# A change to a kernel

A Trainium2 kernel in Tile for eight cores. Each change is traced through the code before it is run; then its result is given, and at the end why.

## The inputs

From the reference program:

~~~python
kernel_name = 'mk_flamingo_gated_d1_seqx_r8_9386bf'
~~~

The reference program's inputs, by name, type and shape, before any split over the cores:

~~~text
x: bfloat16 [64, 64, 256]
ctx_1024: bfloat16 [64, 64, 128]
g_xattn: bfloat16 [1]
g_ffn: bfloat16 [1]
L0_xattn_Wq: bfloat16 [256, 256]
L0_xattn_bq: bfloat16 [256]
L0_xattn_Wk: bfloat16 [128, 256]
L0_xattn_bk: bfloat16 [256]
L0_xattn_Wv: bfloat16 [128, 256]
L0_xattn_bv: bfloat16 [256]
L0_xattn_Wkv_dca: bfloat16 [128, 512]
L0_xattn_bkv_dca: bfloat16 [512]
L0_xattn_qn_w: bfloat16 [16]
L0_xattn_qn_b: bfloat16 [16]
L0_xattn_kn_w: bfloat16 [16]
L0_xattn_kn_b: bfloat16 [16]
L0_xattn_kn_dca_w: bfloat16 [16]
L0_xattn_kn_dca_b: bfloat16 [16]
L0_xattn_Wo: bfloat16 [256, 256]
L0_xattn_bo: bfloat16 [256]
L0_ffn_gate_weight: bfloat16 [8, 256]
L0_ffn_w_gate: bfloat16 [8, 176, 256]
L0_ffn_w_up: bfloat16 [8, 176, 256]
L0_ffn_w_down: bfloat16 [8, 256, 176]
L0_ffn_sw_gate: bfloat16 [352, 256]
L0_ffn_sw_up: bfloat16 [352, 256]
L0_ffn_sw_down: bfloat16 [256, 352]
~~~

## The kernel

This version passes the check below.

~~~python
import numpy as np
import ml_dtypes
from concourse import mybir
BF = mybir.dt.bfloat16
F32 = mybir.dt.float32
I32 = mybir.dt.int32
ACT = mybir.ActivationFunctionType
OP = mybir.AluOpType
AX = mybir.AxisListType
CORES = ("core_a", "core_b", "hbm")
WSZ = 880 + 512
def input_shard_spec():
    return {
        "x": (CORES, None, None),
        "ctx_1024": (CORES, None, None),
        "L0_ffn_w_gate": (CORES, None, None),
        "L0_ffn_w_up": (CORES, None, None),
        "L0_ffn_w_down": (CORES, None, None),
        "L0_ffn_sw_gate": (CORES, None),
        "L0_ffn_sw_up": (CORES, None),
        "L0_ffn_sw_down": (None, CORES),
    }
def _bf(a):
    return np.ascontiguousarray(a.astype(np.float32)).astype(ml_dtypes.bfloat16)
def _consts():
    ident = np.eye(128)
    j = np.arange(128) % 64
    ind = np.zeros((128, 128))
    ind[0] = j < 48
    ind[1] = j >= 48
    ones = np.zeros((128, 128))
    ones[0] = 1.0
    mask = np.stack([j < 48, j >= 48], 1).astype(np.float32)
    p = np.arange(128)
    tab = np.zeros((128, 10))
    tab[:, 0], tab[:, 1] = 1.0, 0.25
    for par in range(2):
        on = ((p // 16) % 2 == par).astype(np.float32)
        for i, sc in enumerate([4.0, 1.0, 4.0, 1.0]):
            tab[:, 2 + 4 * par + i] = sc * on
    pack = np.concatenate([ind, ones, mask, tab], 1)
    neg = np.zeros((2, 16, 2, 16, 2, 64))
    keys = np.arange(64)
    for ih in range(2):
        for jj in range(16):
            for w in range(2):
                neg[ih, jj, w, jj, ih, (keys >= 48) == (w == 1)] = -1.0
    return _bf(ident), _bf(pack), _bf(neg.reshape(64, 2048))
def kernel(tc, ins, outs):
    nc = tc.nc
    out = outs[0]
    x, ctx = ins["x"], ins["ctx_1024"]
    W = {k[3:]: v for k, v in ins.items() if k.startswith("L0_")}
    c_id, c_pk, c_ng = _consts()
    d_id = nc.inline_tensor(c_id, name="kident")
    d_pk = nc.inline_tensor(c_pk, name="kpack")
    d_ng = nc.inline_tensor(c_ng, name="kneg")
    cw_dram = nc.dram_tensor("cw_scratch", [2, 2048], BF)
    with (
        tc.sbuf_pool(name="wp", bufs=1) as wp,
        tc.sbuf_pool(name="ap", bufs=1) as ap,
        tc.sbuf_pool(name="sp", bufs=2) as sp,
        tc.psum_pool(name="pm", bufs=1) as pm,
    ):
        def a2():
            return pm.tile([128, 2, 512], F32, name="a2", tag="a2", bufs=3)
        def tpt():
            return pm.tile([128, 1024], BF, name="tp", tag="tp", bufs=1)
        def tpf():
            return pm.tile([128, 512], F32, name="tpf", tag="tp", bufs=1)
        def act_():
            return pm.tile([128, 1024], BF, name="ac", tag="ac", bufs=1)
        def acf():
            return pm.tile([128, 512], F32, name="acf", tag="ac", bufs=1)
        x_sb = ap.tile([128, 4, 256], BF, name="x_sb")
        xr = x[:, :, :].rearrange("(t b) s d -> (b s) t d", b=2)
        c_sb = ap.tile([128, 4, 128], BF, name="c_sb")
        identt = wp.tile([128, 128], BF, name="ident")
        ident = identt[:]
        wkv = wp.tile([128, 2, 512], BF, name="wkv")
        wq = wp.tile([128, 2, 256], BF, name="wq")
        pk = wp.tile([128, 268], BF, name="pk")
        ind, ones, maskc = pk[:, 0:128], pk[:, 128:256], pk[:, 256:258]
        loads = tc.manual_schedule(engines={mybir.EngineType.Pool, mybir.EngineType.SP})
        loads.__enter__()
        nc.sync.dma_start(out=x_sb[:, 0:2, :], in_=xr[:, 0:2, :])
        nc.scalar.dma_start(out=c_sb[:], in_=ctx[:, :, :].rearrange("(t b) s d -> (b s) t d", b=2))
        nc.gpsimd.dma_start(out=identt[:], in_=d_id[:, :])
        nc.sync.dma_start(out=wkv[:, 0, 0:256], in_=W["xattn_Wk"][:, :])
        nc.scalar.dma_start(out=wkv[:, 1, :], in_=W["xattn_Wkv_dca"][:, :])
        nc.sync.dma_start(out=wkv[:, 0, 256:512], in_=W["xattn_Wv"][:, :])
        nc.scalar.dma_start(out=wq[:], in_=W["xattn_Wq"][:, :].rearrange("(k p) n -> p k n", p=128))
        nc.scalar.preload_act_table_set("natural_log_exp_and_others")
        nc.sync.dma_start(out=x_sb[:, 2:4, :], in_=xr[:, 2:4, :])
        warm = wp.tile([128, 512], BF, name="warm")
        nc.vector.memset(warm[:], 0.0)
        eps_ln = wp.tile([128, 1], F32, name="eps_ln")
        nc.vector.memset(eps_ln[:], 1e-5)
        eps_hd = wp.tile([128, 1], F32, name="eps_hd")
        nc.vector.memset(eps_hd[:], 16e-6)
        ball = wp.tile([128, 16, 3, 16], BF, name="ball")
        nc.vector.memset(ball[:], 0.0)
        bo = wp.tile([128, 256], BF, name="bo")
        nc.vector.memset(bo[:], 0.0)
        ctxm = ap.tile([128, 2, 8, 64], BF, name="ctxm")
        nc.vector.memset(ctxm[:], 0.0)
        nc.gpsimd.dma_start(out=ball[0:1, 0:8, 1:3, :], in_=W["xattn_bk"][:].rearrange("(o h t d) -> o h t d", o=1, h=8, t=2))
        nc.gpsimd.dma_start(out=ball[0:1, 8:16, 1:3, :], in_=W["xattn_bv"][:].rearrange("(o h t d) -> o h t d", o=1, h=8, t=2))
        bd = W["xattn_bkv_dca"][:].rearrange("(o t h d) -> o t h d", o=1, t=2, h=16)
        nc.gpsimd.dma_start(out=ball[1:2, :, 1, :], in_=bd[:, 0, :, :])
        nc.gpsimd.dma_start(out=ball[0:1, :, 0, :], in_=W["xattn_bq"][:].rearrange("(o h d) -> o h d", o=1, h=16))
        nc.gpsimd.dma_start(out=pk[:], in_=d_pk[:, :])
        nc.gpsimd.dma_start(out=ball[1:2, :, 2, :], in_=bd[:, 1, :, :])
        raw = wp.tile([128, 6], BF, name="raw")
        for i, n in enumerate(["qn_w", "qn_b", "kn_w", "kn_b", "kn_dca_w", "kn_dca_b"]):
            (nc.sync if i < 3 else nc.gpsimd).dma_start(out=raw[:, i:i + 1], in_=W["xattn_" + n][:].partition_broadcast(8))
        lnc = wp.tile([128, 10], F32, name="lnc")
        wn1 = wp.tile([128, 2, 256], BF, name="wn1")
        wn2 = wp.tile([92, 2, 256], BF, name="wn2")
        for m, (a, b) in enumerate([("w_gate", "sw_gate"), ("w_up", "sw_up")]):
            nc.sync.dma_start(out=wn1[:, m, :], in_=W["ffn_" + a][0, 0:128, :])
            nc.sync.dma_start(out=wn2[0:48, m, :], in_=W["ffn_" + a][0, 128:176, :])
            nc.sync.dma_start(out=wn2[48:92, m, :], in_=W["ffn_" + b][:, :])
        wdn = wp.tile([128, 2, 220], BF, name="wdn")
        nc.sync.dma_start(out=wdn[:, :, 0:176], in_=W["ffn_w_down"][0, :, :].rearrange("(k p) f -> p k f", p=128))
        nc.sync.dma_start(out=wdn[:, :, 176:220], in_=W["ffn_sw_down"][:, :].rearrange("(k p) f -> p k f", p=128))
        gw = wp.tile([8, 256], BF, name="gw")
        nc.sync.dma_start(out=gw[:], in_=W["ffn_gate_weight"][:, :])
        wo = wp.tile([128, 2, 256], BF, name="wo")
        for c in range(2):
            nc.sync.dma_start(out=wo[64 * c:64 * c + 64, :, :], in_=W["xattn_Wo"][128 * c:128 * c + 128, :].rearrange("(k p) n -> p k n", p=64))
        negsel = wp.tile([64, 2048], BF, name="negsel")
        nc.gpsimd.dma_start(out=negsel[:], in_=d_ng[:, :])
        gb = wp.tile([128, 2], BF, name="gb")
        nc.gpsimd.dma_start(out=gb[:, 0:1], in_=ins["g_xattn"][:].partition_broadcast(128))
        nc.gpsimd.dma_start(out=gb[:, 1:2], in_=ins["g_ffn"][:].partition_broadcast(128))
        nc.gpsimd.dma_start(out=bo[0:1, :], in_=W["xattn_bo"][:].rearrange("(o n) -> o n", o=1))
        maxT = ap.tile([64, 4, 64], BF, name="maxT")
        vaug = ap.tile([128, 8, 8, 34], BF, name="vaug")
        mkf = wp.tile([128, 2], F32, name="mkf")
        for i in range(2):
            nc.gpsimd.tensor_copy(
                out=vaug[:, :, :, 32 + i].rearrange("p b h -> p (b h)").unsqueeze(2),
                in_=maskc[:, i:i + 1].unsqueeze(1).broadcast_to([128, 64, 1]),
            )
        loads.__exit__(None, None, None)
        xnT = ap.tile([128, 2, 512], BF, name="xnT")
        kblk = ap.tile([128, 2, 2, 4, 2, 64], BF, name="kblk")
        qT = ap.tile([128, 2, 512], BF, name="qT")
        wkc = wp.tile([128, 2, 256], BF, name="wkc")
        wqc = wp.tile([128, 2, 256], BF, name="wqc")
        bcs = wp.tile([128, 16, 2], F32, name="bcs")
        bc = wp.tile([128, 16, 2, 16], BF, name="bc")
        tg = wp.tile([128, 2], F32, name="tg")
        mine_w = ap.tile([128, WSZ], BF, name="mine_w")
        every_w = ap.tile([128, 8, WSZ], BF, name="every_w")
        gwT = wp.tile([128, 2, 8], BF, name="gwT")
        hs = {}
        def center(dst, src, n):
            c = sp.tile([128, 32], F32, name="cs", tag="cs")
            nc.vector.tensor_reduce(out=c[:, 0:n], in_=src, axis=AX.X, op=OP.add)
            nc.vector.scalar_tensor_tensor(
                out=dst, in0=c[:, 0:n].unsqueeze(2).broadcast_to([128, n, 16]), scalar=-1.0 / 16,
                in1=src, op0=OP.mult, op1=OP.add,
            )
        def ln_stats1(src, t, mv):
            st = sp.tile([128, 6], F32, name="st", tag="st")
            nc.vector.bn_stats(out=st[:], in_=src[:, t, :])
            nc.vector.bn_aggr(out=mv[:, t % 2, :], in_=st[:])
        def warm_up():
            w = pm.tile([128, 2, 512], F32, name="wps", tag="a2", bufs=3)
            for i in range(8):
                nc.tensor.matmul(w[:, 0, :], lhsT=warm[:, 0:128], rhs=warm[:], start=True, stop=True)
            hs["slotA"] = w
        def xs(h):
            mv = sp.tile([128, 2, 2], F32, name="mv", tag="mv")
            for i in range(2):
                ln_stats1(x_sb, 2 * h + i, mv)
            hs["mv", h] = mv
        def xr(h):
            rs = sp.tile([128, 2], F32, name="rs", tag="rs")
            nc.scalar.activation(out=rs[:], in_=hs["mv", h][:, :, 1], func=ACT.Ln, bias=eps_ln[:])
            nc.scalar.activation(out=rs[:], in_=rs[:], func=ACT.Exp, scale=-0.5)
            hs["rs", h] = rs
        def xn(h):
            mv, rs = hs["mv", h], hs["rs", h]
            hs["xnp", h] = ps = act_()
            for i in range(2):
                t = sp.tile([128, 256], BF, name="xn", tag="xn")
                nc.vector.tensor_scalar(out=t[:], in0=x_sb[:, 2 * h + i, :], scalar1=mv[:, i, 0:1], scalar2=rs[:, i:i + 1], op0=OP.subtract, op1=OP.mult)
                for k in range(2):
                    nc.tensor.transpose(ps[:, k * 256 + i * 128:k * 256 + (i + 1) * 128], t[:, k * 128:(k + 1) * 128], ident)
        def xe(h):
            nc.scalar.copy(out=xnT[:, :, h * 256:(h + 1) * 256], in_=hs["xnp", h][:, 0:512].rearrange("p (k n) -> p k n", k=2))
        def ct():
            hs["cps"] = cps = tpt()
            for t in range(4):
                nc.tensor.transpose(cps[:, t * 128:(t + 1) * 128], c_sb[:, t, :], ident)
        def ce():
            cv = hs["cps"][:, 0:512].rearrange("p (b s) -> p b s", s=64)
            nc.scalar.copy(out=ctxm[:, 0, :, 0:48], in_=cv[:, :, 0:48])
            nc.scalar.copy(out=ctxm[:, 1, :, 48:64], in_=cv[:, :, 48:64])
        def ck():
            center(wkc[:, 0, :].rearrange("p (h d) -> p h d", d=16), wkv[:, 0, :].rearrange("p (h t d) -> p h t d", t=2, d=16)[:, :, 0, :], 16)
            center(wkc[:, 1, :].rearrange("p (h d) -> p h d", d=16), wkv[:, 1, 0:256].rearrange("p (h d) -> p h d", d=16), 16)
        def cq():
            center(wqc[:].rearrange("p k (h d) -> p (k h) d", d=16), wq[:].rearrange("p k (h d) -> p (k h) d", d=16), 32)
        def cb(j):
            nc.vector.tensor_reduce(out=bcs[:, :, j], in_=ball[:, :, j, :], axis=AX.X, op=OP.add)
            nc.vector.scalar_tensor_tensor(
                out=bc[:, :, j, :], in0=bcs[:, :, j:j + 1].broadcast_to([128, 16, 16]),
                scalar=-1.0 / 16, in1=ball[:, :, j, :], op0=OP.mult, op1=OP.add,
            )
        def lnc_cols():
            nc.vector.tensor_tensor(out=lnc[:, 0:6], in0=raw[:], in1=pk[:, 258:264], op=OP.mult)
            nc.vector.tensor_tensor(out=lnc[:, 6:10], in0=raw[:, 2:6], in1=pk[:, 264:268], op=OP.mult)
        def kp(h):
            if h:
                hs["slotB"] = a2()
            ps = hs["k", h] = hs["slotB" if h else "slotA"][:, 0, :]
            for i in range(2):
                o = ps[:, i * 256:(i + 1) * 256]
                b0 = 4 * h + 2 * i
                for w in range(2):
                    nc.tensor.matmul(o, lhsT=ctxm[:, w, b0:b0 + 2, :].rearrange("p b s -> p (b s)"), rhs=wkc[:, w, :], start=(w == 0), stop=False)
                nc.tensor.matmul(o, lhsT=ind, rhs=bc[:, :, 1, :], start=False, stop=True)
        def qp(h):
            ps = hs["q", h] = hs["slotB" if h else "slotA"][:, 1, :]
            for i in range(2):
                t = 2 * h + i
                o = ps[:, i * 256:(i + 1) * 256]
                for k in range(2):
                    nc.tensor.matmul(o, lhsT=xnT[:, k, t * 128:(t + 1) * 128], rhs=wqc[:, k, :], start=(k == 0), stop=False)
                nc.tensor.matmul(o, lhsT=ones, rhs=bc[:, :, 0, :], start=False, stop=True)
        def sq(w, h):
            hs["sq", w, h] = t = sp.tile([128, 512], BF, name="sq", tag="sq" + w)
            nc.scalar.activation(out=t[:], in_=hs[w, h], func=ACT.Square)
        def red(w, h):
            hs["ss", w, h] = t = sp.tile([128, 32], F32, name="ss", tag="ss" + w)
            nc.vector.tensor_reduce(out=t[:], in_=hs["sq", w, h][:].rearrange("p (h d) -> p h d", d=16), axis=AX.X, op=OP.add)
        def rt(w, h):
            hs["rr", w, h] = t = sp.tile([128, 32], F32, name="rr", tag="rr" + w)
            nc.scalar.activation(out=t[:], in_=hs["ss", w, h][:], func=ACT.Ln, bias=eps_hd[:])
            nc.scalar.activation(out=t[:], in_=t[:], func=ACT.Exp, scale=-0.5)
        def mu(w, h):
            hs["nt", w, h] = t = sp.tile([128, 512], BF, name="nt", tag="nt" + w)
            nc.vector.tensor_tensor(
                out=t[:].rearrange("p (h d) -> p h d", d=16), in0=hs[w, h].rearrange("p (h d) -> p h d", d=16),
                in1=hs["rr", w, h][:].unsqueeze(2).broadcast_to([128, 32, 16]), op=OP.mult,
            )
        def tr(w, h):
            hs["T", w, h] = tp = tpt() if w == "k" else act_()
            nt = hs["nt", w, h]
            for i in range(2):
                for c in range(2):
                    nc.tensor.transpose(tp[:, c * 256 + i * 128:c * 256 + (i + 1) * 128], nt[:, i * 256 + c * 128:i * 256 + (c + 1) * 128], ident)
        def ke(h):
            v = hs["T", "k", h][:, 0:512].rearrange("p (c b s) -> p (c b) s", c=2, b=4)
            for par in range(2):
                o = kblk[:, h, :, :, par, :].rearrange("p c b s -> p (c b) s")
                for w, (s0, s1) in enumerate([(0, 48), (48, 64)]):
                    j = 2 + 4 * par + 2 * w
                    if par or h:
                        nc.scalar.activation(out=o[:, :, s0:s1], in_=v[:, :, s0:s1], func=ACT.Identity, scale=lnc[:, j:j + 1], bias=lnc[:, j + 1:j + 2])
                    else:
                        nc.vector.tensor_scalar(out=o[:, :, s0:s1], in0=v[:, :, s0:s1], scalar1=lnc[:, j:j + 1], scalar2=lnc[:, j + 1:j + 2], op0=OP.mult, op1=OP.add)
        def qe(h):
            nc.scalar.activation(
                out=qT[:, :, h * 256:(h + 1) * 256], in_=hs["T", "q", h][:, 0:512].rearrange("p (c n) -> p c n", c=2),
                func=ACT.Identity, scale=lnc[:, 0:1], bias=lnc[:, 1:2],
            )
        def mk_():
            nc.vector.tensor_copy(out=mkf[:], in_=maskc)
        def vp(g):
            hs["v", g] = ps = tpf() if g else acf()
            for bl in range(4):
                b = 4 * g + bl
                for ih in range(2):
                    o = ps[64 * ih:64 * ih + 64, bl * 128:(bl + 1) * 128]
                    vm = wkv[:, 0, :].rearrange("p (c r m t d) -> p c r m t d", c=2, r=2, t=2, d=16)[:, :, ih, :, 1, :]
                    vd = wkv[:, 1, 256:512].rearrange("p (c r m) -> p c r m", c=2, r=2)[:, :, ih, :]
                    vbi = ball[:].rearrange("p (c r m) t d -> p c r m t d", c=2, r=2)[:, :, ih, :, 2, :]
                    nc.tensor.matmul(o, lhsT=ctxm[:, 0, b, :], rhs=vm, start=True, stop=False)
                    nc.tensor.matmul(o, lhsT=ctxm[:, 1, b, :], rhs=vd, start=False, stop=False)
                    nc.tensor.matmul(o, lhsT=ind[:, 0:64], rhs=vbi, start=False, stop=True)
        def ve(g):
            for w in range(2):
                nc.scalar.activation(
                    out=vaug[:, 4 * g:4 * g + 4, :, 16 * w:16 * w + 16].rearrange("p b h d -> p (b h) d"),
                    in_=hs["v", g][:].rearrange("p (h d) -> p h d", d=16), func=ACT.Copy, scale=mkf[:, w:w + 1],
                )
        def wt():
            nc.gpsimd.memset(mine_w[64:128, 1136:1392], 0.0)
            tp = act_()
            for m in range(2):
                for k in range(2):
                    o = (2 * m + k) * 220
                    nc.tensor.transpose(tp[:, o:o + 128], wn1[:, m, k * 128:(k + 1) * 128], ident)
                    nc.tensor.transpose(tp[:, o + 128:o + 220], wn2[:, m, k * 128:(k + 1) * 128], ident[0:92, 0:92])
            nc.scalar.copy(out=mine_w[:, 0:880], in_=tp[:, 0:880])
            tp = tpt()
            for k in range(2):
                nc.tensor.transpose(tp[:, k * 128:(k + 1) * 128], wdn[:, k, 0:128], ident)
                nc.tensor.transpose(tp[0:92, 256 + k * 128:256 + (k + 1) * 128], wdn[:, k, 128:220], ident)
            for k in range(2):
                nc.tensor.transpose(tp[:, 512 + k * 8:512 + k * 8 + 8], gw[:, k * 128:(k + 1) * 128], ident[0:8, 0:8])
            nc.scalar.copy(out=mine_w[:, 880:1136], in_=tp[:, 0:256])
            nc.scalar.copy(out=mine_w[0:92, 1136:1392], in_=tp[0:92, 256:512])
            nc.scalar.copy(out=gwT[:], in_=tp[:, 512:528].rearrange("p (k e) -> p k e", k=2))
            with tc.collective(replica_groups=[list(range(8))], shared_outs=[every_w[:]], sems=1) as cc:
                (recv,) = cc.sems
                cc.remote_dma_broadcast_einops(every_w[:], mine_w[:], remote_sem=recv, repeat="R p f -> S p R f")
                cc.wait_inc(recv, 16, acquire=[every_w[:]])
        def tgu():
            nc.scalar.activation(out=tg[:], in_=gb[:], func=ACT.Exp, scale=2.0)
            nc.vector.tensor_scalar(out=tg[:], in0=tg[:], scalar1=1.0, scalar2=None, op0=OP.add)
            nc.vector.reciprocal(out=tg[:], in_=tg[:])
            nc.vector.tensor_scalar(out=tg[:], in0=tg[:], scalar1=-2.0, scalar2=1.0, op0=OP.mult, op1=OP.add)
        ctxT = ap.tile([128, 2, 512], BF, name="ctxT")
        last_exp = []
        x1 = ap.tile([128, 4, 256], F32, name="x1")
        sts = [dict() for _ in range(4)]
        def S(t):
            st = sts[t]
            h = t // 2
            s = a2()
            for c in range(2):
                for bb in range(2):
                    for i in range(4):
                        b, ih, im = 2 * t + bb, i // 2, i % 2
                        nc.tensor.matmul(
                            s[64 * ih:64 * ih + 64, im, c * 256 + bb * 128:c * 256 + bb * 128 + 128], lhsT=qT[32 * i:32 * i + 32, c, b * 64:(b + 1) * 64],
                            rhs=kblk[32 * i:32 * i + 32, h, c, b % 4, :, :].rearrange("p i s -> p (i s)"), start=True, stop=True,
                        )
            st["s"] = st["sn"] = s
        def Ma(t):
            st = sts[t]
            s = st["s"]
            mx = sp.tile([128, 16, 2], BF, name="mx", tag="mx")
            s3 = s[:].rearrange("p c (h s) -> p (c h) s", s=64)
            nc.vector.tensor_reduce(out=mx[:, :, 0], in_=s3[:, :, 0:48], axis=AX.X, op=OP.max)
            st["mx"], st["s3"] = mx, s3
        def Mb(t):
            st = sts[t]
            nc.vector.tensor_reduce(out=st["mx"][:, :, 1], in_=st["s3"][:, :, 48:64], axis=AX.X, op=OP.max)
        def P(t):
            st = sts[t]
            h = t // 2
            s = a2()
            sv = s[:].rearrange("p m (c r b q) -> p m c r b q", c=2, r=2, b=2)
            for c in range(2):
                for bb in range(2):
                    for par in range(2):
                        for i in range(4):
                            b, ih, im = 2 * t + bb, i // 2, i % 2
                            nc.tensor.matmul(
                                sv[64 * ih:64 * ih + 64, im, c, par, bb, :], lhsT=kblk[32 * i:32 * i + 32, h, c, b % 4, par, :],
                                rhs=qT[32 * i:32 * i + 32, c, b * 64:(b + 1) * 64], start=(c + bb + par == 0), stop=False, skip_group_check=True,
                            )
            st["sT"] = s
        def MTt(t):
            st = sts[t]
            tp = st["sn"][0:32, 0, 0:64].bitcast(BF)
            nc.tensor.transpose(tp[0:32, 0:128], st["mx"][:].rearrange("p h w -> p (h w)"), ident)
            st["mt"] = tp
        def MTc(t):
            tp = sts[t]["mt"]
            for ih in range(2):
                nc.vector.tensor_copy(out=maxT[32 * ih:32 * ih + 32, t, :], in_=tp[0:32, 64 * ih:64 * ih + 64])
        def MTs(t):
            st = sts[t]
            s = st["sT"]
            sv = s[:].rearrange("p m (c r b q) -> p m c r b q", c=2, r=2, b=2)
            for j in range(16):
                im, c, bb, par = j // 8, (j // 4) % 2, (j // 2) % 2, j % 2
                nc.tensor.matmul(
                    sv[:, im, c, par, bb, :], lhsT=negsel[:, j * 128:(j + 1) * 128],
                    rhs=maxT[:, t, :], start=False, stop=(j % 8 == 7), skip_group_check=True,
                )
            st["sT"] = s
        def E(t):
            st = sts[t]
            s = st["sT"]
            pT = sp.tile([128, 2, 2, 2, 2, 64], BF, name="pT", tag="pT")
            for m in range(2):
                last_exp.append(nc.scalar.activation(out=pT[:, m, :, :, :, :].rearrange("p c r b q -> p (c r b q)"), in_=s[:, m, :], func=ACT.Exp))
            st["p"] = pT
        def V(t):
            st = sts[t]
            pT = st["p"]
            s = a2()
            for hh in range(8):
                c, im, par = hh // 4, (hh // 2) % 2, hh % 2
                for bb in range(2):
                    for ih in range(2):
                        nc.tensor.matmul(
                            s[64 * bb:64 * bb + 64, ih, hh * 34:hh * 34 + 34],
                            lhsT=pT[64 * ih:64 * ih + 64, im, c, par, bb, :],
                            rhs=vaug[64 * ih:64 * ih + 64, 2 * t + bb, hh, :], start=True, stop=True,
                        )
            st["v"] = s
        def N(t):
            st = sts[t]
            s = st["v"]
            v = s[:, :, 0:272].rearrange("p r (h n) -> p r h n", n=34)
            rc = sp.tile([128, 2, 8, 2], F32, name="rc", tag="rc")
            nc.vector.reciprocal(out=rc[:], in_=v[:, :, :, 32:34])
            cn = sp.tile([128, 2, 2, 8, 16], BF, name="cn", tag="cn")
            for w in range(2):
                nc.vector.tensor_tensor(
                    out=cn[:, w, :, :, :], in0=v[:, :, :, 16 * w:16 * w + 16],
                    in1=rc[:, :, :, w:w + 1].broadcast_to([128, 2, 8, 16]), op=OP.mult,
                )
            st["cn"] = cn
        def Oa(t):
            st = sts[t]
            cn = st["cn"]
            s = acf()
            for k in range(2):
                for w in range(2):
                    nc.tensor.matmul(s[:, k * 128:(k + 1) * 128], lhsT=cn[:, w, k, :, :].rearrange("p a b -> p (a b)"), rhs=ident, start=(w == 0), stop=(w == 1))
            nc.scalar.copy(out=ctxT[:, :, t * 128:(t + 1) * 128], in_=s[:, 0:256].rearrange("p (k n) -> p k n", k=2))
            st["o"] = s
        def Ob(t):
            s = sts[t]["o"]
            nc.tensor.matmul(s[:, 256:512], lhsT=ones, rhs=bo[:], start=True, stop=False)
            for k in range(2):
                nc.tensor.matmul(s[:, 256:512], lhsT=ctxT[:, k, t * 128:(t + 1) * 128], rhs=wo[:, k, :], start=False, stop=(k == 1))
        def Oc(t):
            s = sts[t]["o"]
            nc.vector.scalar_tensor_tensor(out=x1[:, t, :], in0=s[:, 256:512], scalar=tg[:, 0:1], in1=x_sb[:, t, :], op0=OP.mult, op1=OP.add)
        x2T = ap.tile([128, 2, 512], BF, name="x2T")
        xlT = ap.tile([128, 2, 512], BF, name="xlT")
        cwb = ap.tile([128, 2, 8, 256], BF, name="cwb")
        def rsqrt_newton(r, v, eps):
            vh = sp.tile([128, 2], F32, name="vh", tag="vh")
            ve = sp.tile([128, 2], F32, name="ve", tag="ve")
            t = sp.tile([128, 2], F32, name="nt_", tag="nt_")
            nc.vector.tensor_scalar(out=ve[:], in0=v, scalar1=eps, scalar2=None, op0=OP.add)
            nc.vector.tensor_scalar(out=vh[:], in0=ve[:], scalar1=-0.5, scalar2=None, op0=OP.mult)
            nc.vector.tensor_scalar(out=r.bitcast(I32), in0=ve[:].bitcast(I32), scalar1=1, scalar2=None, op0=OP.arith_shift_right)
            nc.vector.tensor_scalar(out=r.bitcast(I32), in0=r.bitcast(I32), scalar1=-1, scalar2=0x5F3759DF, op0=OP.mult, op1=OP.add)
            for _ in range(3):
                nc.vector.tensor_tensor(out=t[:], in0=r, in1=r, op=OP.mult)
                nc.vector.tensor_tensor(out=t[:], in0=t[:], in1=vh[:], op=OP.mult)
                nc.vector.scalar_tensor_tensor(out=r, in0=t[:], scalar=1.5, in1=r, op0=OP.add, op1=OP.mult)
        def la(h):
            mv = sp.tile([128, 2, 2], F32, name="mv2", tag="mv2")
            for i in range(2):
                ln_stats1(x1, 2 * h + i, mv)
            rs = sp.tile([128, 2], F32, name="rs2", tag="rs2")
            if h == 0:
                nc.scalar.activation(out=rs[:], in_=mv[:, :, 1], func=ACT.Ln, bias=eps_ln[:])
                last_exp.append(nc.scalar.activation(out=rs[:], in_=rs[:], func=ACT.Exp, scale=-0.5))
            else:
                rsqrt_newton(rs[:], mv[:, :, 1], 1e-5)
            nm = sp.tile([128, 2], F32, name="nm", tag="nm")
            nc.vector.scalar_tensor_tensor(out=nm[:], in0=mv[:, :, 0], scalar=-1.0, in1=rs[:], op0=OP.mult, op1=OP.mult)
            hs["l", h] = mv, rs, nm
        def lb(h):
            mv, rs, nm = hs["l", h]
            hs["lp", h] = ps = tpt()
            xh = sp.tile([128, 2, 256], BF, name="xh", tag="xh")
            xf = sp.tile([128, 2, 256], F32, name="xf", tag="xf")
            xl = sp.tile([128, 2, 256], BF, name="xl", tag="xl")
            for i in range(2):
                t = 2 * h + i
                nc.vector.tensor_scalar(out=xh[:, i, :], in0=x1[:, t, :], scalar1=mv[:, i, 0:1], scalar2=rs[:, i:i + 1], op0=OP.subtract, op1=OP.mult)
                for k in range(2):
                    nc.tensor.transpose(ps[:, k * 256 + i * 128:k * 256 + (i + 1) * 128], xh[:, i, k * 128:(k + 1) * 128], ident)
                nc.scalar.activation(out=xf[:, i, :], in_=x1[:, t, :], func=ACT.Identity, scale=rs[:, i:i + 1], bias=nm[:, i:i + 1])
                nc.gpsimd.tensor_tensor(out=xl[:, i, :], in0=xf[:, i, :], in1=xh[:, i, :], op=OP.subtract)
            hs["xl", h] = xl
        def lc(h):
            ps, xl = hs["lp", h], hs["xl", h]
            nc.vector.tensor_copy(out=x2T[:, :, h * 256:(h + 1) * 256], in_=ps[:, 0:512].rearrange("p (k n) -> p k n", k=2))
        def ld(h):
            xl = hs["xl", h]
            pl = tpt()
            for i in range(2):
                for k in range(2):
                    nc.tensor.transpose(pl[:, k * 256 + i * 128:k * 256 + (i + 1) * 128], xl[:, i, k * 128:(k + 1) * 128], ident)
            nc.scalar.copy(out=xlT[:, :, h * 256:(h + 1) * 256], in_=pl[:, 0:512].rearrange("p (k n) -> p k n", k=2))
        def route(h):
            lg = tpf()
            for i in range(2):
                t = 2 * h + i
                n = 0
                for src in (x2T, xlT):
                    for k in range(2):
                        nc.tensor.matmul(lg[:, i * 8:i * 8 + 8], lhsT=src[:, k, t * 128:(t + 1) * 128], rhs=gwT[:, k, :], start=(n == 0), stop=(n == 3))
                        n += 1
            lgv = lg[:, 0:16].rearrange("p (t e) -> p t e", e=8)
            sh = [128, 2, 8]
            m8 = sp.tile(sh, F32, name="m8", tag="m8")
            for i in range(2):
                nc.vector.max(out=m8[:, i, :], in_=lgv[:, i, :])
            ls = sp.tile(sh, F32, name="ls", tag="ls")
            nc.vector.tensor_tensor(out=ls[:], in0=lgv, in1=m8[:, :, 0:1].broadcast_to(sh), op=OP.subtract)
            mk = sp.tile(sh, F32, name="mk", tag="mk")
            nc.vector.tensor_tensor(out=mk[:], in0=lgv, in1=m8[:, :, 1:2].broadcast_to(sh), op=OP.is_ge)
            th = sp.tile(sh, F32, name="th", tag="th")
            nc.scalar.activation(out=th[:], in_=ls[:], func=ACT.Tanh, scale=0.5)
            den = sp.tile(sh, F32, name="den", tag="den")
            nc.vector.tensor_scalar(out=den[:], in0=th[:], scalar1=-1.0, scalar2=1.0, op0=OP.mult, op1=OP.add)
            nc.vector.reciprocal(out=den[:], in_=den[:])
            ee = sp.tile(sh, F32, name="ee", tag="ee")
            nc.vector.scalar_tensor_tensor(out=ee[:], in0=th[:], scalar=1.0, in1=den[:], op0=OP.add, op1=OP.mult)
            zz = sp.tile([128, 2], F32, name="zz", tag="zz")
            nc.vector.tensor_reduce(out=zz[:], in_=ee[:], axis=AX.X, op=OP.add)
            em = sp.tile(sh, F32, name="em", tag="em")
            nc.vector.tensor_tensor(out=em[:], in0=ee[:], in1=mk[:], op=OP.mult)
            z2 = sp.tile([128, 2], F32, name="z2", tag="z2")
            nc.vector.tensor_reduce(out=z2[:], in_=em[:], axis=AX.X, op=OP.add)
            nc.vector.scalar_tensor_tensor(out=z2[:], in0=zz[:], scalar=1e-20, in1=z2[:], op0=OP.mult, op1=OP.add)
            nc.vector.reciprocal(out=z2[:], in_=z2[:])
            cw = sp.tile(sh, BF, name="cw", tag="cw")
            nc.vector.tensor_tensor(out=cw[:], in0=em[:], in1=z2[:].unsqueeze(2).broadcast_to(sh), op=OP.mult)
            cwp = tpt()
            for i in range(2):
                nc.tensor.transpose(cwp[0:8, i * 128:(i + 1) * 128], cw[:, i, :], ident)
            cwT = sp.tile([8, 256], BF, name="cwT", tag="cwT")
            nc.vector.tensor_copy(out=cwT[:], in_=cwp[0:8, 0:256])
            nc.sync.dma_start(out=cw_dram[h, :].rearrange("(e n) -> e n", e=8), in_=cwT[:])
            nc.sync.dma_start(out=cwb[:, h, :, :].rearrange("p e n -> p (e n)"), in_=cw_dram[h, :].partition_broadcast(128))
        with tc.manual_schedule(engines={mybir.EngineType.PE, mybir.EngineType.Activation, mybir.EngineType.DVE}):
            warm_up(); xs(0); xr(0); ct(); xn(0); ce(); ck(); xe(0); cb(1); kp(0)
            cq(); mk_(); vp(0); sq("k", 0); cb(0); ve(0); qp(0); kp(1); red("k", 0); sq("q", 0)
            lnc_cols(); rt("k", 0); xs(1); red("q", 0); xr(1); sq("k", 1); mu("k", 0); rt("q", 0); xn(1); tr("k", 0)
            red("k", 1); xe(1); ke(0); qp(1); mu("q", 0); tr("q", 0); rt("k", 1); sq("q", 1); mu("k", 1); qe(0)
            red("q", 1); S(0); S(1); rt("q", 1); mu("q", 1); P(0); tr("k", 1); tr("q", 1); Ma(0); Mb(0)
            ke(1); MTt(0); qe(1); Ma(1); MTc(0); MTs(0); Mb(1); E(0); MTt(1); MTc(1)
            P(1); MTs(1); V(0); E(1); wt(); N(0); V(1); N(1); tgu(); S(2)
            Oa(0); S(3); Ma(2); Ob(0); Mb(2); P(2); MTt(2); Oc(0); Ma(3); MTc(2)
            MTs(2); Oa(1); Mb(3); E(2); vp(1); ve(1); MTt(3); Ob(1); MTc(3); P(3)
            Oc(1); MTs(3); E(3); la(0); V(2); N(2); lb(0); V(3); N(3); lc(0)
            Oa(2); Ob(2); Oc(2); Oa(3); Ob(3); Oc(3)
        pre = nc.scalar.preload_act_table_set("silu_and_others")
        for e in last_exp:
            tc.add_manual_dep(pre.ins, e.ins.name, mybir.DependencyInfo(mybir.DependencyClass.NoSync, mybir.DependencyReason.DATA), reason="table")
        ld(0); route(0)
        la(1); lb(1); lc(1); ld(1); route(1)
        hT = ap.tile([128, 2, 8, 2, 256], BF, name="hT")
        accs = []
        def gate_up(h, n, ps):
            e0, second = 2 * (n // 2), n % 2
            f, off = (92, 128) if second else (128, 0)
            for m in range(2):
                for j in range(2):
                    for k in range(2):
                        o = (2 * m + k) * 220 + off
                        nc.tensor.matmul(ps[0:f, m, j * 256:(j + 1) * 256], lhsT=every_w[:, e0 + j, o:o + f], rhs=x2T[:, k, h * 256:(h + 1) * 256], start=(k == 0), stop=(k == 1))
            sg = sp.tile([128, 512], BF, name="sg", tag="sg")
            nc.scalar.activation(out=sg[0:f, :], in_=ps[0:f, 0, :], func=ACT.Silu)
            nc.vector.tensor_tensor(out=hT[0:f, h, n, :, :].rearrange("p j n -> p (j n)"), in0=sg[0:f, :], in1=ps[0:f, 1, :], op=OP.mult)
        def down(h, n):
            e0, second = 2 * (n // 2), n % 2
            f, r, off = (92, 48, 1136) if second else (128, 128, 880)
            nc.vector.tensor_tensor(out=hT[0:r, h, n, :, :], in0=hT[0:r, h, n, :, :], in1=cwb[0:r, h, e0:e0 + 2, :], op=OP.mult)
            for j in range(2):
                for i in range(2):
                    nc.tensor.matmul(
                        accs[h][:, i * 256:(i + 1) * 256], lhsT=hT[0:f, h, n, j, i * 128:(i + 1) * 128],
                        rhs=every_w[0:f, e0 + j, off:off + 256], start=(n == 0 and j == 0 and i == 0),
                        stop=(n == 7 and j == 1 and i == 1), skip_group_check=True,
                    )
        mine = ap.tile([128, 4, 256], BF, name="mine")
        every = [ap.tile([128, 8, 512], BF, name=f"every{h}") for h in range(2)]
        ov = out[:, :, :].rearrange("b s d -> (b s) d").rearrange("(r h i p) d -> h p r i d", p=128, i=2, h=2)
        seq = [(h, n) for h in range(2) for n in range(8)]
        plan = {4: 1, 5: 1, 6: 1, 7: 1, 8: 2, 9: 2, 10: 2, 11: 1, 12: 1, 13: 1, 14: 1, 15: 2}
        done = 0
        with tc.collective(replica_groups=[list(range(8))], shared_outs=[e[:] for e in every], sems=2) as cc:
            recvs = cc.sems
            def finish(h):
                for i in range(2):
                    t = 2 * h + i
                    nc.vector.scalar_tensor_tensor(out=mine[:, t, :], in0=accs[h][:, i * 256:(i + 1) * 256], scalar=tg[:, 1:2], in1=x1[:, t, :], op0=OP.mult, op1=OP.add)
                cc.remote_dma_broadcast_einops(every[h][:], mine[:, 2 * h:2 * h + 2, :].rearrange("p t n -> p (t n)"), remote_sem=recvs[h], repeat="R p f -> S p R f")
                cc.wait_inc(recvs[h], 16, acquire=[every[h][:]])
                for i in range(2):
                    (nc.sync if i else nc.scalar).dma_start(out=ov[h][:, :, i, :], in_=every[h][:, :, i * 256:(i + 1) * 256])
            for s, (h, n) in enumerate(seq):
                gate_up(h, n, a2())
                for _ in range(plan.get(s, 0)):
                    dh, dn = seq[done]
                    if dn == 0:
                        accs.append(acf() if dh == 0 else tpf())
                    down(dh, dn)
                    done += 1
                    if dn == 7:
                        finish(dh)
            assert done == 15 or done == 16, done
            while done < 16:
                down(*seq[done])
                done += 1
                if done == 16:
                    finish(1)
~~~

## The check

Each version is built for the chip and then run in the instruction-level simulator with its race detector on. The run must end, and the outputs must be finite and agree with the reference within bounds. A version can fail by a data race, a semaphore race, a deadlock, NaN or inf, wrong values, a read of memory that it has not written, or a refusal by the build. The simulator fills memory that was never written with NaN and refuses most reads of bytes that still belong to an earlier tile. Tile gives a tile its slot at its first write; tiles of one tag take their slots in the order in which the code first writes them, while other ready work may be reordered; a deadlock over slots is found when the kernel is built. The race detector takes semaphore waits and drains, with what follows from them, as order. Queue order serves between TensorE's matmuls and transposes, except in the row-tile case below; on another engine it does not order a compute instruction's write after an earlier compute instruction's read, whatever the distance. It also counts as data races, when nothing orders them, two engines on one PSUM bank and 32-partition quadrant, reads included; two matmuls from different row tiles of one tiling mode into one bank and quadrant; and two Pool instructions in which different Q7 cores both read or both write the same 16 partitions, the cores being counted from each operand's start partition. A wait on an engine's compute instruction covers its earlier compute instructions. Most reads of SBUF or PSUM bytes last written under another tensor's name are refused, padding included.

## Change 1, to the kernel above

~~~diff
--- before.py
+++ after.py
@@ -433,16 +433,14 @@
         xlT = ap.tile([128, 2, 512], BF, name="xlT")
         cwb = ap.tile([128, 2, 8, 256], BF, name="cwb")
         def rsqrt_newton(r, v, eps):
-            vh = sp.tile([128, 2], F32, name="vh", tag="vh")
             ve = sp.tile([128, 2], F32, name="ve", tag="ve")
             t = sp.tile([128, 2], F32, name="nt_", tag="nt_")
             nc.vector.tensor_scalar(out=ve[:], in0=v, scalar1=eps, scalar2=None, op0=OP.add)
-            nc.vector.tensor_scalar(out=vh[:], in0=ve[:], scalar1=-0.5, scalar2=None, op0=OP.mult)
             nc.vector.tensor_scalar(out=r.bitcast(I32), in0=ve[:].bitcast(I32), scalar1=1, scalar2=None, op0=OP.arith_shift_right)
             nc.vector.tensor_scalar(out=r.bitcast(I32), in0=r.bitcast(I32), scalar1=-1, scalar2=0x5F3759DF, op0=OP.mult, op1=OP.add)
             for _ in range(3):
-                nc.vector.tensor_tensor(out=t[:], in0=r, in1=r, op=OP.mult)
-                nc.vector.tensor_tensor(out=t[:], in0=t[:], in1=vh[:], op=OP.mult)
+                nc.vector.scalar_tensor_tensor(out=t[:], in0=r, scalar=-0.5, in1=r, op0=OP.mult, op1=OP.mult)
+                nc.vector.tensor_tensor(out=t[:], in0=t[:], in1=ve[:], op=OP.mult)
                 nc.vector.scalar_tensor_tensor(out=r, in0=t[:], scalar=1.5, in1=r, op0=OP.add, op1=OP.mult)
         def la(h):
             mv = sp.tile([128, 2, 2], F32, name="mv2", tag="mv2")
@@ -481,7 +479,7 @@
                 for k in range(2):
                     nc.tensor.transpose(pl[:, k * 256 + i * 128:k * 256 + (i + 1) * 128], xl[:, i, k * 128:(k + 1) * 128], ident)
             nc.scalar.copy(out=xlT[:, :, h * 256:(h + 1) * 256], in_=pl[:, 0:512].rearrange("p (k n) -> p k n", k=2))
-        def route(h):
+        def r_a(h):
             lg = tpf()
             for i in range(2):
                 t = 2 * h + i
@@ -501,6 +499,10 @@
             nc.vector.tensor_tensor(out=mk[:], in0=lgv, in1=m8[:, :, 1:2].broadcast_to(sh), op=OP.is_ge)
             th = sp.tile(sh, F32, name="th", tag="th")
             nc.scalar.activation(out=th[:], in_=ls[:], func=ACT.Tanh, scale=0.5)
+            hs["r", h] = th, mk
+        def r_b(h):
+            th, mk = hs["r", h]
+            sh = [128, 2, 8]
             den = sp.tile(sh, F32, name="den", tag="den")
             nc.vector.tensor_scalar(out=den[:], in0=th[:], scalar1=-1.0, scalar2=1.0, op0=OP.mult, op1=OP.add)
             nc.vector.reciprocal(out=den[:], in_=den[:])
@@ -516,6 +518,9 @@
             nc.vector.reciprocal(out=z2[:], in_=z2[:])
             cw = sp.tile(sh, BF, name="cw", tag="cw")
             nc.vector.tensor_tensor(out=cw[:], in0=em[:], in1=z2[:].unsqueeze(2).broadcast_to(sh), op=OP.mult)
+            hs["cw", h] = cw
+        def r_c(h):
+            cw = hs["cw", h]
             cwp = tpt()
             for i in range(2):
                 nc.tensor.transpose(cwp[0:8, i * 128:(i + 1) * 128], cw[:, i, :], ident)
@@ -523,6 +528,63 @@
             nc.vector.tensor_copy(out=cwT[:], in_=cwp[0:8, 0:256])
             nc.sync.dma_start(out=cw_dram[h, :].rearrange("(e n) -> e n", e=8), in_=cwT[:])
             nc.sync.dma_start(out=cwb[:, h, :, :].rearrange("p e n -> p (e n)"), in_=cw_dram[h, :].partition_broadcast(128))
+        def pre():
+            p = nc.scalar.preload_act_table_set("silu_and_others")
+            for e in last_exp:
+                tc.add_manual_dep(p.ins, e.ins.name, mybir.DependencyInfo(mybir.DependencyClass.NoSync, mybir.DependencyReason.DATA), reason="table")
+        hT = ap.tile([128, 2, 8, 2, 256], BF, name="hT")
+        accs = []
+        def G(q):
+            h, n = q // 8, q % 8
+            e0, second = 2 * (n // 2), n % 2
+            f, off = (92, 128) if second else (128, 0)
+            ps = a2()
+            for m in range(2):
+                for j in range(2):
+                    for k in range(2):
+                        o = (2 * m + k) * 220 + off
+                        nc.tensor.matmul(ps[0:f, m, j * 256:(j + 1) * 256], lhsT=every_w[:, e0 + j, o:o + f], rhs=x2T[:, k, h * 256:(h + 1) * 256], start=(k == 0), stop=(k == 1))
+            sg = sp.tile([128, 512], BF, name="sg", tag="sg", bufs=3)
+            nc.scalar.activation(out=sg[0:f, :], in_=ps[0:f, 0, :], func=ACT.Silu)
+            hs["g", q] = ps, sg, f
+        def H(q):
+            h, n = q // 8, q % 8
+            ps, sg, f = hs["g", q]
+            nc.vector.tensor_tensor(out=hT[0:f, h, n, :, :].rearrange("p j n -> p (j n)"), in0=sg[0:f, :], in1=ps[0:f, 1, :], op=OP.mult)
+        def down(q, i):
+            h, n = q // 8, q % 8
+            e0, second = 2 * (n // 2), n % 2
+            f, off = (92, 1136) if second else (128, 880)
+            for j in range(2):
+                nc.tensor.matmul(
+                    accs[h][:, i * 256:(i + 1) * 256], lhsT=hT[0:f, h, n, j, i * 128:(i + 1) * 128],
+                    rhs=every_w[0:f, e0 + j, off:off + 256], start=(n == 0 and j == 0 and i == 0),
+                    stop=(n == 7 and j == 1), skip_group_check=True,
+                )
+        def D(q):
+            h, n = q // 8, q % 8
+            e0, r = 2 * (n // 2), 48 if n % 2 else 128
+            if n == 0:
+                accs.append(tpf() if h else acf())
+            nc.vector.tensor_tensor(out=hT[0:r, h, n, :, :], in0=hT[0:r, h, n, :, :], in1=cwb[0:r, h, e0:e0 + 2, :], op=OP.mult)
+            down(q, 0)
+            if h == 0:
+                down(q, 1)
+        def T():
+            for n in range(8):
+                down(8 + n, 1)
+        mine = ap.tile([128, 4, 256], BF, name="mine")
+        every = [ap.tile([128, 8, n], BF, name=f"every{k}") for k, n in enumerate((512, 256, 256))]
+        ov = out[:, :, :].rearrange("b s d -> (b s) d").rearrange("(r t p) d -> t p r d", p=128, t=4)
+        def F(p):
+            ts = (0, 1) if p == 0 else (p + 1,)
+            for t in ts:
+                nc.vector.scalar_tensor_tensor(out=mine[:, t, :], in0=accs[t // 2][:, (t % 2) * 256:(t % 2) * 256 + 256], scalar=tg[:, 1:2], in1=x1[:, t, :], op0=OP.mult, op1=OP.add)
+            cc = hs["cc"]
+            cc.remote_dma_broadcast_einops(every[p][:], mine[:, ts[0]:ts[-1] + 1, :].rearrange("p t n -> p (t n)"), remote_sem=cc.sems[p], repeat="R p f -> S p R f")
+            cc.wait_inc(cc.sems[p], 16, acquire=[every[p][:]])
+            for i, t in enumerate(ts):
+                nc.sync.dma_start(out=ov[t], in_=every[p][:, :, i * 256:(i + 1) * 256])
         with tc.manual_schedule(engines={mybir.EngineType.PE, mybir.EngineType.Activation, mybir.EngineType.DVE}):
             warm_up(); xs(0); xr(0); ct(); xn(0); ce(); ck(); xe(0); cb(1); kp(0)
             cq(); mk_(); vp(0); sq("k", 0); cb(0); ve(0); qp(0); kp(1); red("k", 0); sq("q", 0)
@@ -530,69 +592,17 @@
             red("k", 1); xe(1); ke(0); qp(1); mu("q", 0); tr("q", 0); rt("k", 1); sq("q", 1); mu("k", 1); qe(0)
             red("q", 1); S(0); S(1); rt("q", 1); mu("q", 1); P(0); tr("k", 1); tr("q", 1); Ma(0); Mb(0)
             ke(1); MTt(0); qe(1); Ma(1); MTc(0); MTs(0); Mb(1); E(0); MTt(1); MTc(1)
-            P(1); MTs(1); V(0); E(1); wt(); N(0); V(1); N(1); tgu(); S(2)
-            Oa(0); S(3); Ma(2); Ob(0); Mb(2); P(2); MTt(2); Oc(0); Ma(3); MTc(2)
-            MTs(2); Oa(1); Mb(3); E(2); vp(1); ve(1); MTt(3); Ob(1); MTc(3); P(3)
-            Oc(1); MTs(3); E(3); la(0); V(2); N(2); lb(0); V(3); N(3); lc(0)
-            Oa(2); Ob(2); Oc(2); Oa(3); Ob(3); Oc(3)
-        pre = nc.scalar.preload_act_table_set("silu_and_others")
-        for e in last_exp:
-            tc.add_manual_dep(pre.ins, e.ins.name, mybir.DependencyInfo(mybir.DependencyClass.NoSync, mybir.DependencyReason.DATA), reason="table")
-        ld(0); route(0)
-        la(1); lb(1); lc(1); ld(1); route(1)
-        hT = ap.tile([128, 2, 8, 2, 256], BF, name="hT")
-        accs = []
-        def gate_up(h, n, ps):
-            e0, second = 2 * (n // 2), n % 2
-            f, off = (92, 128) if second else (128, 0)
-            for m in range(2):
-                for j in range(2):
-                    for k in range(2):
-                        o = (2 * m + k) * 220 + off
-                        nc.tensor.matmul(ps[0:f, m, j * 256:(j + 1) * 256], lhsT=every_w[:, e0 + j, o:o + f], rhs=x2T[:, k, h * 256:(h + 1) * 256], start=(k == 0), stop=(k == 1))
-            sg = sp.tile([128, 512], BF, name="sg", tag="sg")
-            nc.scalar.activation(out=sg[0:f, :], in_=ps[0:f, 0, :], func=ACT.Silu)
-            nc.vector.tensor_tensor(out=hT[0:f, h, n, :, :].rearrange("p j n -> p (j n)"), in0=sg[0:f, :], in1=ps[0:f, 1, :], op=OP.mult)
-        def down(h, n):
-            e0, second = 2 * (n // 2), n % 2
-            f, r, off = (92, 48, 1136) if second else (128, 128, 880)
-            nc.vector.tensor_tensor(out=hT[0:r, h, n, :, :], in0=hT[0:r, h, n, :, :], in1=cwb[0:r, h, e0:e0 + 2, :], op=OP.mult)
-            for j in range(2):
-                for i in range(2):
-                    nc.tensor.matmul(
-                        accs[h][:, i * 256:(i + 1) * 256], lhsT=hT[0:f, h, n, j, i * 128:(i + 1) * 128],
-                        rhs=every_w[0:f, e0 + j, off:off + 256], start=(n == 0 and j == 0 and i == 0),
-                        stop=(n == 7 and j == 1 and i == 1), skip_group_check=True,
-                    )
-        mine = ap.tile([128, 4, 256], BF, name="mine")
-        every = [ap.tile([128, 8, 512], BF, name=f"every{h}") for h in range(2)]
-        ov = out[:, :, :].rearrange("b s d -> (b s) d").rearrange("(r h i p) d -> h p r i d", p=128, i=2, h=2)
-        seq = [(h, n) for h in range(2) for n in range(8)]
-        plan = {4: 1, 5: 1, 6: 1, 7: 1, 8: 2, 9: 2, 10: 2, 11: 1, 12: 1, 13: 1, 14: 1, 15: 2}
-        done = 0
-        with tc.collective(replica_groups=[list(range(8))], shared_outs=[e[:] for e in every], sems=2) as cc:
-            recvs = cc.sems
-            def finish(h):
-                for i in range(2):
-                    t = 2 * h + i
-                    nc.vector.scalar_tensor_tensor(out=mine[:, t, :], in0=accs[h][:, i * 256:(i + 1) * 256], scalar=tg[:, 1:2], in1=x1[:, t, :], op0=OP.mult, op1=OP.add)
-                cc.remote_dma_broadcast_einops(every[h][:], mine[:, 2 * h:2 * h + 2, :].rearrange("p t n -> p (t n)"), remote_sem=recvs[h], repeat="R p f -> S p R f")
-                cc.wait_inc(recvs[h], 16, acquire=[every[h][:]])
-                for i in range(2):
-                    (nc.sync if i else nc.scalar).dma_start(out=ov[h][:, :, i, :], in_=every[h][:, :, i * 256:(i + 1) * 256])
-            for s, (h, n) in enumerate(seq):
-                gate_up(h, n, a2())
-                for _ in range(plan.get(s, 0)):
-                    dh, dn = seq[done]
-                    if dn == 0:
-                        accs.append(acf() if dh == 0 else tpf())
-                    down(dh, dn)
-                    done += 1
-                    if dn == 7:
-                        finish(dh)
-            assert done == 15 or done == 16, done
-            while done < 16:
-                down(*seq[done])
-                done += 1
-                if done == 16:
-                    finish(1)
+            P(1); MTs(1); S(2); E(1); V(0); tgu(); Ma(2); Mb(2); MTt(2); N(0)
+            V(1); MTc(2); P(2); S(3); MTs(2); N(1); Oa(0); E(2); Ma(3); Ob(0)
+            Mb(3); MTt(3); wt(); Oc(0); MTc(3); P(3); Oa(1); MTs(3); E(3); Ob(1)
+            Oc(1); la(0); vp(1); V(2); N(2); lb(0); ve(1); V(3); lc(0); pre()
+            N(3)
+            with tc.collective(replica_groups=[list(range(8))], shared_outs=[e[:] for e in every], sems=3) as cc:
+                hs["cc"] = cc
+                G(0); Oa(2); ld(0); Ob(2); G(1); H(0); Oc(2); Oa(3); r_a(0); Ob(3)
+                H(1); Oc(3); r_b(0); G(2); la(1); r_c(0); H(2); lb(1); G(3); lc(1)
+                H(3); G(4); H(4); ld(1); G(5); H(5); r_a(1); G(6); H(6); r_b(1)
+                D(0); G(7); H(7); r_c(1); D(1); D(2); G(8); H(8); D(3); D(4)
+                G(9); H(9); D(5); D(6); G(10); H(10); D(7); F(0); G(11); H(11)
+                G(12); H(12); D(8); D(9); G(13); H(13); D(10); D(11); G(14); H(14)
+                D(12); D(13); G(15); H(15); D(14); D(15); F(1); T(); F(2)
~~~

### Trace

1. Hunks in order.
   - `rsqrt_newton` drops `vh` and folds -0.5 into a `scalar_tensor_tensor`.
   - `route` is split into `r_a`, `r_b` and `r_c`, passing `hs["r", h]` and `hs["cw", h]`. The tp-tag tiles `lg` and `cwp` stay.
   - The silu load becomes `pre()`.
   - `gate_up`, `down` and `finish` become `G`, `H`, `D`, `T` and `F`; `sg` gets `bufs=3`, and `every` becomes three tiles of 512, 256 and 256 columns with `sems=3`.
   - The schedule from `P(1)` on is rewritten. It moves `S(2)`, `wt`, `vp(1)`, `ve(1)` and `pre`, and pulls the routing, FFN and collective into the manual schedule.

2. Newton step. Before: t = r·r, then t·(-0.5·ve). Now: `scalar=-0.5, in1=r, op0=OP.mult, op1=OP.mult` gives (-0.5·r)·r, then times `ve[:]`. Both equal -0.5·ve·r², since a factor of 0.5 is exact in fp32. `ve` is written by the first `tensor_scalar`. All operands are fp32 in SBUF on VectorE. Same values.

3. Split routing. `th` and `mk` are written in `r_a(h)` and read in `r_b(h)`; `ls` stays inside `r_a`. `lg` has its last reader, the `is_ge` operation, inside `r_a`, so the tp slot frees there. `cw` crosses from `r_b` to `r_c` with two slots per tag and two halves in all. Nothing is lost.

4. The a2 tag, three slots, under the new order. After `P(1)` the slots hold S1, P0 and P1. `S(2)` and `V(0)` take those of P0 (free after `E(0)`) and S1 (free after `MTc(1)`). `V(1)` takes P1's after `E(1)`, which is written earlier. `P(2)` and `S(3)` take S2's (after `MTc(2)`) and V0's (after `N(0)`). `P(3)` takes V1's after `N(1)`. `V(2)` and `V(3)` use P2's, S3's or P3's. `G(0)` to `G(2)` find V2's, V3's or P3's free after `N(2)`, `N(3)` and `E(3)`. Each later G needs an H or Silu written earlier. No cycle here.

5. The ac tag, one slot: tr q1, `Oa(0)`, `wt`, `Oa(1)`, `Oa(2)`, `Oa(3)`, `accs[0]`. `wt()` stands before `Oc(0)`, yet `Oc(0)` is the last reader of `Oa(0)`'s tile. Does PE waiting in `wt` for that slot block `Oc(0)`? `Oc(0)` is on DVE after `Mb(3)`; it needs `Ob(0)`, which PE issues before `wt`, and `tg` from the earlier `tgu()`. `MTc(3)` follows `Oc(0)` on DVE, and its PE source `MTt(3)` is also before `wt`. So DVE advances, frees the slot, and PE continues.

6. The tp tag, one slot: tr k1, `wt`, `vp(1)`, `lb(0)`, `ld(0)`, `lg`, `cwp`, `lb(1)`, `ld(1)`, `lg`, `cwp`, `accs[1]`. The notable pair is `vp(1); V(2); N(2); lb(0); ve(1)`: `lb(0)`'s transposes need the slot that only `ve(1)` frees. ACT meets `lb(0)`'s `xf` activations before `ve(1)`; these read `x1`, `rs` and `nm`, none of which come from the blocked transposes. ACT passes on to `ve(1)`, the slot frees, and `lb(0)` goes on. No deadlock.

7. That same pair raises another question: who writes the bytes that `V(2)` reads? The line is `Oc(1); la(0); vp(1); V(2); N(2); lb(0); ve(1); V(3); lc(0); pre()`.
   - `V(t)` reads `rhs=vaug[64 * ih:64 * ih + 64, 2 * t + bb, hh, :]`; for t=2 that is blocks 4 and 5, all 34 columns.
   - `ve(g)` writes `vaug[:, 4 * g:4 * g + 4, :, 16 * w:16 * w + 16]`: `ve(0)` covers blocks 0 to 3 and `ve(1)` blocks 4 to 7.
   - The remaining writer is the `nc.gpsimd.tensor_copy` loop, which fills `vaug[:, :, :, 32 + i]`, columns 32 and 33 only. No memset of `vaug` exists.

   `V(0)` reads blocks 0 and 1, `V(1)` 2 and 3: both are covered by `ve(0)`. `V(2)` reads blocks 4 and 5, columns 0 to 31, before their only writer.

8. Could the dependency tracking put `ve(1)` first? Dependencies follow the order in which accesses are written. With `V(2)` written first, `ve(1)` becomes a write after a read and waits for `V(2)`. The manual schedule also keeps PE in the written order. In the old order `vp(1); ve(1)` stood well ahead of `V(2)`; the change moved only part of the pair with it. So the first matmul of `V(2)`, hh=0, bb=0, ih=0, streams columns 0 to 31 of block 4 that nothing has written. `vaug` comes from `ap` with `bufs=1`, under one name, so no earlier tile supplies those bytes. They are the NaN fill, and `N(2)` would carry it through `cn` to `x1[:, 2, :]`.

9. Remaining places.
   - `pre()` follows `E(3)` and `la(0)`, which hold every entry of `last_exp`; `la(1)` uses Newton.
   - `accs[1]`: the single `start` at n=0, j=0, i=0 clears the bank's bits, so `T()`'s first matmuls on columns 256 to 511 overwrite and later ones add, as the Trainium skill's PSUM page describes for groups on disjoint columns.
   - `F(1)` reads that bank on DVE before `T()` writes it; they share one tile and one bank, and Tile serializes same-bank pairs of two engines.
   - `ov` as "(r t p)" equals the old "(r h i p)" with t = 2h+i.
   - `every` keeps 1024 columns in total; `sg` grows by 1 KiB.
   - The internals of `cc` and its waits are not printed.

10. Weighing. Everything else closes. The read of `vaug` blocks 4 and 5 ahead of `ve(1)` is certain on every schedule, since the written order makes the writer wait for the reader. It is met during the run, at `V(2)`, before any FFN work for the second half. The forecast is a read of never-written memory; the NaN it would bring (E) is its consequence and the nearest alternative label.

Verdict before the run: it reads memory that it has not written, or goes out of bounds (chance of passing: 3 in 100).

### Result

The version read memory that it had not written, or went out of bounds.

~~~text
concourse.bass_interp.WorkerFailure: Worker process crashed during simulation: 1 (exit code 1), 2 (exit code 1), 3 (exit code 1), 4 (exit code 1), 5 (exit code 1), 6 (exit code 1), 7 (exit code 1), 8 (exit code 1)
Worker 1 raised RuntimeError: Attempt to read data for sbuf tensor vaug_172 (id: 28) accessed memory that's partially uninitialized
(The other workers' errors are in this exception's `raised`, and on stderr.)
~~~

## Trying a fix

Steps 7 and 8 found it: `vaug_172` in the message is the tile `vaug`, whose blocks 4 and 5 `V(2)` reads ahead of `ve(1)`. Workers 1 to 8 all crash. The repair must put that writer between `vp(1)` and `V(2)`.

~~~diff
--- before.py
+++ after.py
@@ -596,5 +596,5 @@
             V(1); MTc(2); P(2); S(3); MTs(2); N(1); Oa(0); E(2); Ma(3); Ob(0)
             Mb(3); MTt(3); wt(); Oc(0); MTc(3); P(3); Oa(1); MTs(3); E(3); Ob(1)
-            Oc(1); la(0); vp(1); V(2); N(2); lb(0); ve(1); V(3); lc(0); pre()
+            Oc(1); la(0); vp(1); ve(1); V(2); N(2); lb(0); V(3); lc(0); pre()
             N(3)
             with tc.collective(replica_groups=[list(range(8))], shared_outs=[e[:] for e in every], sems=3) as cc:
~~~

`ve(1)` now fills blocks 4 to 7 before `V(2)` and `V(3)` read them. It needs only `vp(1)` and the early `mkf`, and it frees the tp slot before `lb(0)` claims it, so no new wait cycle appears. Slot counts and space stay unchanged. The remaining risk is a fault hidden later in the run: the collective inside the manual schedule, or the second half's accumulation finished by `T()` after `F(1)`. Chance of passing: 85 in 100.

The patched version passed the check.

The passing run confirms the cause: with `ve(1)` ahead of `V(2)`, blocks 4 and 5 have their writer before their reader. It also takes the collective inside the manual schedule and the `T()` after `F(1)` through the check; the patched version was not run on a chip. The patch cures the fault and gives up only the written place of `ve(1)` behind `lb(0)`. The printed code shows no other reader to mend.

## Why change 1 failed

The deciding rule is that Tile derives dependencies from the accesses in written order: a writer placed after a reader waits for that reader and is never its source. That `V(2)` came first can be read from the printed schedule, and the two runs bear the cause out. Before the change, `vp(1); ve(1)` stood together well ahead of `V(2)`.

A chip would be harmed as well: `V(2)` would multiply whatever SBUF held there, so the attention output of `t=2`, a quarter of the rows, would be wrong (not run).

The trace in hindsight. The forecast before the first run was right, and by the real cause. Step 7 decided it, by setting the blocks that `V(2)` reads against those that `ve(0)` and `ve(1)` write. Step 8 closed the escape that `ve(1)` might run first. Both hold.

One slip is in step 9: it says that `E(3)` and `la(0)` hold every entry of `last_exp`, but `E(0)`, `E(1)` and `E(2)` append to it too. All of them stand ahead of `pre()`, so nothing turns on it.

The patched version keeps what steps 5 and 9 looked at, so those places hid no fault that the check finds. It alters the order that step 6 weighed, but the failing version had already been built and had reached the simulator, and a deadlock over slots would have been found at the build. The `cc` internals stay unseen, as step 9 says.

To carry over. When a reschedule splits a producer pair such as `vp(1); ve(1)`, check that the step which writes the consumer's buffer, not only the step before it, still stands ahead of the first reader of those blocks.
